# A change to a kernel

A Trainium2 kernel in raw Bass. Each change is traced through the code before it is run; then its result is given, and at the end why.

## The inputs

The reference program's inputs, by name, type and shape:

~~~text
x: float32 [3125, 48]
src: int32 [100000]
dst: int32 [100000]
edge_attr_40: float32 [100000, 40]
edge_type_8: int32 [100000]
edge_weight: float32 [100000]
edge_weight1: float32 [100000, 1]
node_type_119: int32 [3125]
node_vec: float32 [3125]
L0_gnn_Wq: float32 [4, 48, 48]
L0_gnn_gq: float32 [4, 48]
L0_gnn_bq: float32 [4, 48]
L0_gnn_Wk: float32 [4, 48, 48]
L0_gnn_gk: float32 [4, 48]
L0_gnn_bk: float32 [4, 48]
L0_gnn_Wm: float32 [4, 48, 48]
L0_gnn_Wu: float32 [4, 96, 48]
L0_gnn_go: float32 [4, 48]
L0_gnn_bo: float32 [4, 48]
L0_gnn_F1W: float32 [40, 48]
L0_gnn_F1b: float32 [48]
L0_gnn_F2W: float32 [48, 48]
L0_gnn_F2b: float32 [48]
L0_gnn_gn: float32 [48]
L0_gnn_bn: float32 [48]
L0_gnn_emb: float32 [119, 32]
L0_gnn_adapt: float32 [32, 32]
L3_gnn_weight1: float32 [8, 48, 48]
L3_gnn_weight2: float32 [8, 48, 48]
L3_gnn_bias1: float32 [48]
L3_gnn_bias2: float32 [48]
~~~

## The kernel

This version passes the check below. Parts that the changes do not touch are left out, as marked.

~~~python
import math
from contextlib import ExitStack
import numpy as np
import concourse.bass as bass
import concourse.mybir as mybir
F32 = mybir.dt.float32
BF16 = mybir.dt.bfloat16
F16 = mybir.dt.float16
I32 = mybir.dt.int32
ALU = mybir.AluOpType
ACT = mybir.ActivationFunctionType
X = mybir.AxisListType.X
P = 128
N = 3125
E = 100000
H = 48
RBF = 40
# ... lines 18 to 20 left out
NB = -(-N // P)
TAIL = N - (NB - 1) * P
EP = 125
ET = E // EP
PAIRS = NB * NB
G = 4
T = -(-(E // P + PAIRS + (G - 1) * NB) // (4 * G)) * (4 * G)
NG = T // G
PAD = 48
CW, W, NORM, SL, DL, GIDX = 50, 51, 52, 53, 54, 55
GATES = 56
RW = GATES + H
META = GATES - CW
# ... lines 34 to 40 stand in the diff
FIRST = 2048
SW = H + 1
SPB = 10
CHUNK = 50
ROW = 2 * P * NB
HOT = 3
CAP = 60.0
class Chain:
    def __init__(self, engine, sem, base=0):
        self.engine, self.sem, self.base, self.n = engine, sem, base, 0
    def note(self, instruction):
        self.n += 1
        instruction.then_inc(self.sem, 1)
    def step(self, instruction):
        self.note(instruction)
        self.engine.wait_ge(self.sem, self.base + self.n)
def sort_edges(nc, mem, io):
    KT = 20
    RT = 8
# ... lines 60 to 62 left out
    RSLOTS = 4
    STEPS = 18
    READ = RT + 1
    FR = 12
    with ExitStack() as ctx:
        def sb(name, shape, dt):
            return ctx.enter_context(nc.sbuf_tensor(name, shape, dt))
        def ps(name, shape, dt=F32):
            return ctx.enter_context(nc.psum_tensor(name, shape, dt))
        def sem(name):
            return ctx.enter_context(nc.semaphore(name))
        sblk = sb("sblk", [EP, ET], F32)
        dblk = sb("dblk", [EP, ET], F32)
# ... lines 76 to 82 left out
        def sb(name, shape, dt):
            return inner.enter_context(nc.sbuf_tensor(name, shape, dt))
# ... lines 85 to 91 left out
        turn = sb("turn", [EP, ET], F32)
# ... lines 93 to 99 left out
        tiles = sb("tiles", [NB, NB], F32)
        ends = sb("ends", [NB, NB], F32)
        rows = sb("rows", [NB, 1], F32)
        before = sb("before", [NB, 1], F32)
        base = sb("base", [NB, NB], F32)
# ... lines 105 to 109 left out
        counts = sb("counts", [NB, NB], F32)
# ... lines 111 to 132 left out
        def inner_ps(name, shape, dt=F32):
            return inner.enter_context(nc.psum_tensor(name, shape, dt))
# ... lines 135 to 138 left out
        with nc.Block() as block:
            @block.sync
            def _(sp):
# ... lines 142 to 146 left out
                whole = mem["REC"].rearrange("(p k r) w -> p k r w", p=P, r=FR)
                for k in range(T // FR):
                    sp.dma_start(whole[:, k], fill[:]).then_inc(s_filled, 16)
# ... lines 150 to 153 left out
                sp.wait_ge(s_filled, 16 * (T // FR) + 128)
            @block.gpsimd
            def _(pool):
# ... lines 157 to 160 left out
                nc.gpsimd.iota(iota25[:], [[1, NB]], base=0, channel_multiplier=0,
                               allow_small_or_imprecise_dtypes=True).then_inc(s_const, 1)
# ... lines 163 to 316 left out
                    ch.step(v.tensor_copy(mem["pair"][:, a:a + w], pair_ps[:, c, 0:w]))
                    ch.step(v.tensor_copy(mem["sblk_t"][:, a:a + w], sb_ps[:, c, 0:w]))
        inner.close()
        def sb(name, shape, dt):
            return ctx.enter_context(nc.sbuf_tensor(name, shape, dt))
        rec = sb("rec", [EP, RSLOTS, RT, RW], F32)
# ... lines 323 to 327 left out
        places = sb("places", [NB, 2, RT, 2, NB], F32)
        part = sb("part", [EP, RT, 2, NB], F32)
# ... lines 330 to 336 left out
        place = sb("place", [EP, RSLOTS, RT], I32)
# ... lines 338 to 342 left out
        s_zero = sem("s_zero")
        s_ea = [sem(f"s_ea{b}") for b in range(RSLOTS)]
        s_scat = [sem(f"s_scat{b}") for b in range(RSLOTS)]
        s_hot = sem("s_hot")
        s_meta = sem("s_meta")
        s_turned = sem("s_turned")
# ... lines 349 to 361 left out
        turned = [ps(f"turned{b}", [NB, RT, P], BF16) for b in range(2)]
# ... lines 363 to 367 left out
        with nc.Block() as block:
# ... lines 369 to 423 left out
            def _(pe):
                def lists(n, slot, first):
                    b = slot % 2
                    pe.wait_ge(s_hot, n * 2 + 2)
# ... lines 428 to 435 left out
                    last.then_inc(s_turned, 1)
                def filters(n, slot, first):
                    pe.wait_ge(s_eat[slot], loaded(n, slot, 16, RSLOTS))
                    pe.sem_inc(s_tick, 1)
# ... lines 440 to 443 left out
                def starts(n, slot, first):
                    pe.wait_ge(s_evac, n + 1)
                    pe.sem_inc(s_tick, 1)
# ... lines 447 to 463 left out
            def _(dve):
# ... lines 465 to 468 left out
                dve.wait_ge(s_zero, 1)
                def hots(n, slot, first):
                    b = slot % 2
                    cols = bass.ds(n * RT, RT)
                    iota = iota25[:].unsqueeze(1).to_broadcast([EP, RT, NB])
                    v.tensor_tensor(ohc[:, b], dblk[:, cols].unsqueeze(2).to_broadcast([EP, RT, NB]), iota,
                                    ALU.is_equal)
                    v.tensor_copy(keyp[:, b], key[:, cols]).then_inc(s_hot, 1)
                    v.tensor_tensor(ohb[:, b], sblk[:, cols].unsqueeze(2).to_broadcast([EP, RT, NB]), iota,
                                    ALU.is_equal).then_inc(s_hot, 1)
                def ranks(n, slot, first):
# ... lines 480 to 482 left out
                    if not first:
                        dve.wait_ge(s_scat[slot], loaded(n, slot, 16 * RT, RSLOTS) - 16 * RT)
                    v.tensor_copy(rec[:, slot, :, CW:GATES], meta[:, cols]).then_inc(s_meta, 1)
# ... lines 486 to 503 left out
                    dve.sem_inc(s_place, 1)
                    assert ch.n == STEPS, ch.n
                def weigh(n, slot, first):
                    dve.wait_ge(s_gate, n + 1)
                    v.tensor_tensor(rec[:, slot, :, GATES:RW], gate[:],
                                    meta[:, bass.ds(n * RT, RT), 0:1].to_broadcast([EP, RT, H]), ALU.mult
                                    ).then_inc(s_gated, 1)
                in_turns(dve, [(hots, 0), (ranks, 1), (weigh, 1)], RSLOTS, RSTEPS)
                ch = Chain(dve, s_dve2, RSTEPS * STEPS)
                place2 = mem["place2"][:]
                lane, tile = pos2[:].bitcast(I32), keyf[:].bitcast(I32)
                ch.step(v.tensor_copy(place2, pos2[:]))
                ch.note(v.tensor_scalar(lane, place2, P - 1, 2, ALU.bitwise_and, ALU.logical_shift_left))
                ch.step(v.tensor_scalar(tile, place2, 7, G - 1, ALU.logical_shift_right, ALU.bitwise_and))
# ... lines 518 to 520 left out
def constants(nc, mem):
    with nc.sbuf_tensor("diff", [P, P], F32) as diff, nc.semaphore("s_diff") as s_diff, \
            nc.semaphore("s_made") as s_made, nc.Block() as block:
        @block.gpsimd
        def _(pool):
            nc.gpsimd.iota(diff[:], [[1, P]], base=0, channel_multiplier=-1,
                           allow_small_or_imprecise_dtypes=True).then_inc(s_diff, 1)
            for name in ("iota", "iota_bf"):
                nc.gpsimd.iota(mem[name][:], [[1, P]], base=0, channel_multiplier=0,
                               allow_small_or_imprecise_dtypes=True).then_inc(s_diff, 1)
        @block.vector
        def _(dve):
            dve.wait_ge(s_diff, 3)
            for name in ("ident_bf", "ident_hf", "ident"):
                nc.vector.tensor_scalar(mem[name][:], diff[:], 0.0, None, ALU.is_equal).then_inc(s_made, 1)
            nc.vector.tensor_scalar(mem["upper"][:], diff[:], 0.0, None, ALU.is_gt).then_inc(s_made, 1)
            nc.vector.tensor_scalar(mem["lower"][:], diff[:], 0.0, None, ALU.is_lt).then_inc(s_made, 1)
            nc.vector.tensor_scalar(mem["apart"][:], diff[:], 0.0, -BIG, ALU.not_equal, ALU.mult).then_inc(s_made, 1)
# ... lines 539 to 571 stand in the diff
                ch = Chain(dve, s_tab)
# ... lines 573 to 579 stand in the diff
                ch.note(v.tensor_scalar(mem["fresh"][:], mem["goes_on"][:], 0.0, -2 * BIG, ALU.is_equal, ALU.mult))
                ch.step(v.tensor_tensor(upto[:], sblk_g[0:1].unsqueeze(1).to_broadcast([1, NB, NG]),
# ... lines 582 to 597 stand in the diff
                                               by_group(sblk)[:, :, 0], ALU.mult, ALU.add))
                blk2 = mem["blk2"][:]
                ch.step(v.tensor_scalar(blk2, blk2, float(NB - 1), None, ALU.min))
                ch.note(v.tensor_scalar(sums_at[:], blk2, float(SPB), float(512 - SPB * SW), ALU.is_ge, ALU.mult))
                ch.step(v.tensor_scalar(bank[:], blk2, float(2 * SPB), float(512 - SPB * SW), ALU.is_ge, ALU.mult))
                ch.step(v.tensor_tensor(sums_at[:], sums_at[:], bank[:], ALU.add))
# ... lines 604 to 610 stand in the diff
        hd = room.sb("hd", [P, SLOTS, G, P], BF16)
# ... lines 612 to 654 stand in the diff
                        act.wait_ge(s_sums, n - 1)
                    nc.scalar.copy(hs_wide[:, b % 2], turned[:, b, :, 2]).then_inc(s_wide, 1)
                def weighted(n, b, first):
                    act.wait_ge(s_hot, n + 1)
                    for j in range(G):
# ... lines 660 to 676 stand in the diff
                    pe.wait_ge(s_hot, n + 1)
                    if past(n, 2):
                        pe.wait_ge(s_turned, n - 1)
                    for j in range(G):
                        nc.tensor.transpose(ptr[b % 2][:, j, 0], hd[:, b, j], mem["ident_bf"][:])
                        last = nc.tensor.transpose(ptr[b % 2][:, j, 1], turned[:, b, j, 2], mem["ident_bf"][:])
                    last.then_inc(s_ptr, 1)
# ... lines 684 to 706 stand in the diff
                                               ALU.is_equal)
                    last.then_inc(s_hs, 1)
                def destinations(n, b, first):
# ... lines 710 to 731 stand in the diff
    mem = {}
    mem["REC"] = dram("REC", [T * P, RW])
    mem["REC_G"] = mem["REC"].rearrange("(g p r) w -> g p (r w)", p=P, r=G)
    mem["REC2"] = dram("REC2", [T2 * P, META - 2])
    mem["REC2_G"] = mem["REC2"].rearrange("(g p r) w -> g p (r w)", p=P, r=G)
    mem["META"] = dram("META", [EP, ET, META])
# ... lines 738 to 744 stand in the diff
        mem[name] = nc.alloc_sbuf_tensor("m_" + name, shape, dt)
    return mem
def early(nc, ctx, mem, tiles):
    for name, shape, dt in tiles:
        mem[name] = ctx.enter_context(nc.sbuf_tensor("m_" + name, shape, dt, side="right"))
def numbers(mem, n, a, b):
    return mem["REC_G"][bass.ds(n, 1)].rearrange("g p (j w) -> p (g j) w", w=RW)[:, :, a:b]
class Room:
    def __init__(self, nc, ctx, prefix):
        self.nc, self.ctx, self.prefix, self.sems = nc, ctx, prefix, []
        ctx.callback(self.clear)
    def sb(self, name, shape, dt=F32):
        return self.ctx.enter_context(self.nc.sbuf_tensor(self.prefix + name, shape, dt))
    def ps(self, name, shape, dt=F32):
        return self.ctx.enter_context(self.nc.psum_tensor(self.prefix + name, shape, dt))
    def sem(self, name):
        self.sems.append(self.nc.alloc_semaphore(self.prefix + name))
        return self.sems[-1]
# ... lines 763 to 765 left out
def in_turns(engine, stages, slots=2, count=NG):
    most = max(lag for _, lag in stages)
    def turn(n, slot):
        for stage, lag in stages:
            if isinstance(n, int):
                if 0 <= n - lag < count:
                    stage(n - lag, (n - lag) % slots, n - lag < slots)
            else:
                stage(n - lag, (slot - lag) % slots, False)
# ... lines 775 to 782 left out
def laps(engine, stages, slots=12, count=NG):
    most = max(lag for _, lag in stages)
    assert most < slots and count % slots == 0
    def turn(n, slot, lap):
        for stage, lag in stages:
            if isinstance(n, int):
                if 0 <= n - lag < count:
                    stage(n - lag, (n - lag) % slots, (n - lag) // slots)
            else:
                stage(n - lag, (slot - lag) % slots, lap if slot >= lag else lap - 1)
# ... lines 793 to 800 left out
def loaded(n, slot, each, slots):
    return each * (n // slots) + each if isinstance(n, int) else (each // slots) * (n - slot) + each
def past(n, count):
    return not isinstance(n, int) or n >= count
# ... lines 805 to 820 left out
def norm(nc, dve, ch, sc, out, x, g=None, b=None):
# ... lines 822 to 854 left out
def turn_nodes(nc, pe, x, w, banks, s_turned, s_copied, ident):
    for q in range(-(-NB // 4)):
# ... lines 857 to 860 left out
        last.then_inc(s_turned, 1)
# ... lines 862 to 868 left out
    for name, shape, dt in (("h", [P, NB, H], F32), ("x", [P, NB, H], F32), ("mult", [P, NB], F32),
                            ("logm", [P, NB], F32), ("sums", [P, NB, SW], F32),
                            ("rows", [P, 2 + 2 * LAYERS, H], F32),
                            ("nothing", [1, P], F32), ("zeros", [1, SPB * SW], F32)):
        mem[name] = nc.alloc_sbuf_tensor("m_" + name, shape, dt)
# ... lines 874 to 879 left out
        room = Room(nc, ctx, "i_")
# ... lines 881 to 887 left out
        s_zero, s_z, s_x, s_w, s_ei = (room.sem(n) for n in ("s_zero", "s_z", "s_x", "s_w", "s_ei"))
        s_turned, s_copied, s_ej, s_dve, s_clip, s_log = (
            room.sem(n) for n in ("s_turned", "s_copied", "s_ej", "s_dve", "s_clip", "s_log"))
# ... lines 891 to 929 left out
            def _(act):
                act.wait_ge(s_clip, 1)
                nc.scalar.activation(mem["logm"][:], clipped[:], ACT.Ln).then_inc(s_log, 1)
                copy_turned(nc, act, eiT, GD, banks, s_turned, s_copied)
# ... lines 934 to 950 left out
                v.tensor_scalar(clipped[:], mem["mult"][:], 1.0, None, ALU.max).then_inc(s_clip, 1)
                dve.wait_ge(s_x, 32)
                ch.note(v.tensor_tensor(gd[:, :, 0:H], mem["x"][:], per_node(mem["mult"][:], H), ALU.mult))
                ch.note(v.tensor_copy(gd[:, :, 80], mem["mult"][:]))
# ... lines 955 to 963 left out
    _, values = nc.values_load_multi_w_load_instructions(
        mem["where"][0:1, bass.ds(n * WHERE, WHERE)], engines=[nc.tensor.engine], min_val=0,
        max_val=(NB - 1) * (DW * FIRST + SW3),
        skip_runtime_bounds_check_because="tile_tables works them out from blocks below NB")
    return values
def first_places(pe, mem, values):
    first = pe.snap(values[0] >> 11)
    at = [v.with_bounds(min_val=0, max_val=(NB - 1) * DW) for v in (first, *values[1:])]
    for j in range(2):
        for base in mem["table_d_at"]:
# ... lines 974 to 978 left out
        for base in mem["table_d_at"]:
            pe.to_reg(at[j] * 2 + base)
    for base in mem["table_s_at"]:
# ... lines 982 to 984 left out
    _, values = nc.values_load_multi_w_load_instructions(
        mem["spot"][0:1, bass.ds(n * G, G)], engines=[nc.tensor.engine], min_val=0, max_val=3 * 512 - SW,
        skip_runtime_bounds_check_because="tile_tables works them out from blocks below NB")
# ... lines 988 to 990 left out
        last = nc.tensor.matmul(out, hot, table[k][:, bass.ds(at, w)], start=(k == 0), stop=(k == 2))
# ... lines 992 to 994 left out
        last = nc.tensor.matmul(sums[:, c, 0:SPB * SW], mem["nothing"][:], mem["zeros"][:], start=True, stop=False,
                                skip_group_check=True)
# ... lines 997 to 1003 left out
        ch.step(v.tensor_copy(mem["sums"][:, c * SPB:c * SPB + n], sums[:, c, 0:n * SW].rearrange(
            "p (c w) -> p c w", w=SW)))
def gate_pass(nc, mem):
    SLOTS = 12
    KEPT = 4
    with ExitStack() as ctx:
        room = Room(nc, ctx, "g_")
        rec = room.sb("rec", [P, SLOTS, G, RW - CW])
# ... lines 1012 to 1026 left out
        sums = [room.ps(f"sums{b}", [P, 512]) for b in range(2)]
# ... lines 1028 to 1031 left out
            def _(sp):
                def load(n, b, lap):
                    if past(n, SLOTS):
                        sp.wait_ge(s_msg, n - (SLOTS - 1))
                    sp.dma_start(rec[:, b], numbers(mem, n, CW, RW)).then_inc(s_in[b], 16)
                    if past(n, SLOTS):
                        sp.wait_ge(s_agg, n - (SLOTS - 1))
                    sp.dma_start(hot[:, b].rearrange("p g k c -> p (g k c)"),
                                 mem["OHT"][bass.ds(n, 1)].rearrange("g p w -> p (g w)")).then_inc(s_in[b], 16)
                laps(sp, [(load, 0)], SLOTS)
# ... lines 1042 to 1122 left out
                add_groups(nc, dve, ch, mem, parts, mem["goes_on"][:])
def after_gate(nc, mem):
    with ExitStack() as ctx:
        room = Room(nc, ctx, "ag_")
# ... lines 1127 to 1131 left out
            def _(act):
                norm_root(nc, act, sc, 1)
            @block.vector
            def _(dve):
                v = nc.vector
                ch = Chain(dve, s_dve)
                ch.step(v.tensor_scalar(total[:], mem["sums"][:, :, H], 1e-8, None, ALU.max))
                ch.step(v.reciprocal(total[:], total[:]))
                ch.step(v.tensor_tensor(mem["h"][:], mem["sums"][:, :, 0:H], per_node(total[:], H), ALU.mult))
                ch.step(v.tensor_tensor(mem["h"][:], mem["h"][:], mem["x"][:], ALU.add))
                norm(nc, dve, ch, sc, mem["h"][:], mem["h"][:], mem["rows"][:, 0], mem["rows"][:, 1])
def attention_tables(nc, mem, io, layer):
    with ExitStack() as ctx:
        room = Room(nc, ctx, f"t{layer}_")
        hT = room.sb("hT", [H, NB * P])
        w = room.sb("w", [H, 2 * H])
        rows = room.sb("rows", [P, 4, H])
# ... lines 1149 to 1152 left out
        s_w, s_dve, s_turned, s_copied, s_qk = (room.sem(n) for n in ("s_w", "s_dve", "s_turned", "s_copied", "s_qk"))
# ... lines 1154 to 1158 left out
            def _(sp):
                sp.dma_start(w[:, 0:H], io["L0_gnn_Wq"][layer]).then_inc(s_w, 16)
                sp.dma_start(w[:, H:2 * H], io["L0_gnn_Wk"][layer]).then_inc(s_w, 16)
                for k, name in enumerate(("gq", "bq", "gk", "bk")):
                    sp.dma_start(rows[:, k], io["L0_gnn_" + name][layer].partition_broadcast(P)).then_inc(s_w, 16)
            @block.scalar
            def _(act):
                copy_turned(nc, act, hT, H, banks, s_turned, s_copied)
                norm_root(nc, act, sc, 1)
                norm_root(nc, act, sc, 2)
            @block.tensor
            def _(pe):
                turn_nodes(nc, pe, mem["h"], H, banks, s_turned, s_copied, mem["ident"][:])
                pe.wait_ge(s_copied, QUADS)
                pe.wait_ge(s_w, 96)
                for c in range(NB):
                    last = nc.tensor.matmul(qk[:, c // 5, (c % 5) * 2 * H:(c % 5 + 1) * 2 * H],
                                            hT[:, c * P:(c + 1) * P], w[:], start=True, stop=True)
                last.then_inc(s_qk, 1)
# ... lines 1178 to 1197 left out
    SLOTS = 12
    KEPT = 4
    with ExitStack() as ctx:
        room = Room(nc, ctx, f"s{layer}_")
        rec = room.sb("rec", [P, SLOTS, G, SW])
# ... lines 1203 to 1225 left out
        sums = room.ps("sums", [P, 512])
# ... lines 1227 to 1230 left out
            def _(sp):
                def load(n, b, lap):
                    if past(n, SLOTS):
                        sp.wait_ge(s_raw, n - (SLOTS - 1))
                    sp.dma_start(rec[:, b], numbers(mem, n, 0, SW)).then_inc(s_in[b], 16)
                    if past(n, SLOTS):
                        sp.wait_ge(s_agg, n - (SLOTS - 1))
                    sp.dma_start(hot[:, b].rearrange("p g k c -> p (g k c)"),
                                 mem["OHT"][bass.ds(n, 1)].rearrange("g p w -> p (g w)")).then_inc(s_in[b], 16)
                laps(sp, [(load, 0)], SLOTS)
# ... lines 1241 to 1333 left out
                def products(n, b, lap):
                    dve.wait_ge(s_key, n + 1)
                    v.tensor_tensor(prod[:], key[:], gotq[b % 2][:], ALU.mult).then_inc(s_prod, 1)
# ... lines 1337 to 1359 left out
            def _(act):
                act.wait_ge(s_scale, 1)
                nc.scalar.activation(scale, scale, ACT.Exp).then_inc(s_exp, 1)
# ... lines 1363 to 1373 left out
                ch.step(v.tensor_tensor(scale[:, 0], scale[:, 0], mem["goes_on"][:], ALU.mult))
# ... lines 1375 to 1377 left out
def add_groups(nc, dve, ch, mem, parts, carry):
    v = nc.vector
    last = []
    for w in range(SW):
        ch.note(v.tensor_tensor_scan(parts[:, w], carry, parts[:, w], 0.0, ALU.mult, ALU.add))
        if w % 6 == 2 and len(last) < NB:
            c = len(last)
            _, at = nc.values_load_multi_w_load_instructions(
                mem["last"][0:1, c:min(c + G, NB)], engines=[dve.engine], min_val=0, max_val=NG - 1,
                skip_runtime_bounds_check_because="tile_tables counts the groups of a block")
            last += list(at)
    dve.wait_ge(ch.sem, ch.base + ch.n)
    for c in range(NB):
        ch.note(v.tensor_copy(mem["sums"][:, c], parts[:, :, bass.ds(last[c], 1)].rearrange("p w o -> p (w o)")))
    dve.wait_ge(ch.sem, ch.base + ch.n)
def update(nc, mem, io, layer):
    with ExitStack() as ctx:
        room = Room(nc, ctx, f"u{layer}_")
# ... lines 1396 to 1403 left out
        s_w, s_dve, s_turned, s_copied, s_turned2, s_copied2, s_mean, s_m, s_mc, s_z = (
            room.sem(n) for n in ("s_w", "s_dve", "s_turned", "s_copied", "s_turned2", "s_copied2", "s_mean", "s_m",
# ... lines 1406 to 1410 left out
        with nc.Block() as block:
            @block.sync
            def _(sp):
                sp.dma_start(wm[:], io["L0_gnn_Wm"][layer]).then_inc(s_w, 16)
                sp.dma_start(wu[:], io["L0_gnn_Wu"][layer].rearrange("(k p) n -> p k n", p=H)).then_inc(s_w, 16)
            @block.scalar
            def _(act):
                copy_turned(nc, act, hT, H, banks, s_turned, s_copied)
                copy_turned(nc, act, mT, H, banks, s_turned2, s_copied2)
                for q in range(QUADS):
                    n = min(4, NB - 4 * q) * P
                    act.wait_ge(s_m, q + 1)
                    nc.scalar.copy(aT[:, 4 * q * P:4 * q * P + n], mbank[q % 2][:, 0:n]).then_inc(s_mc, 1)
                norm_root(nc, act, sc, 1)
# ... lines 1425 to 1445 left out
            def _(dve):
                v = nc.vector
                ch = Chain(dve, s_dve)
                ch.step(v.tensor_scalar(den[:], mem["sums"][:, :, H], 1e-10, None, ALU.add))
                ch.step(v.reciprocal(den[:], den[:]))
                v.tensor_tensor(mean[:], mem["sums"][:, :, 0:H], per_node(den[:], H), ALU.mult).then_inc(s_mean, 1)
# ... lines 1452 to 1462 left out
        room = Room(nc, ctx, f"r{k}_")
# ... lines 1464 to 1467 left out
            def _(act):
                norm_root(nc, act, sc, 1)
            @block.vector
            def _(dve):
                ch = Chain(dve, s_dve)
                ch.step(nc.vector.tensor_tensor(mem["x"][:], mem["x"][:], add, ALU.add))
                norm(nc, dve, ch, sc, out, mem["x"][:])
def propagate(nc, mem, half, steps, degrees, chunks):
    SLOTS = 3
# ... lines 1477 to 1479 left out
    SIDE = P // 2
# ... lines 1481 to 1485 left out
    with ExitStack() as ctx:
        room = Room(nc, ctx, f"p{half}_")
# ... lines 1488 to 1491 left out
        add = room.sb("add", [P, EVEN * P])
# ... lines 1493 to 1495 left out
        s_row = [room.sem(f"s_row{u}") for u in range(SLOTS)]
        s_held = [room.sem(f"s_held{r}") for r in range(len(HELD))]
        s_used, s_f, s_dve, s_deg, s_root, s_x, s_up, s_back, s_sum = (
            room.sem(n) for n in ("s_used", "s_f", "s_dve", "s_deg", "s_root", "s_x", "s_up", "s_back", "s_sum"))
        s_tick = room.sem("s_tick")
        s_chunk = [room.sem(f"s_chunk{b}") for b in range(2)]
        s_second = [room.sem(f"s_second{b}") for b in range(2)]
        moved = nodes(mem["sums"][0:EP])
        numbers_of = [moved[:, b * CHUNK * META:(b + 1) * CHUNK * META].rearrange("p (t w) -> p t w", w=META)
                      for b in range(2)]
# ... lines 1506 to 1512 stand in the diff
            n = len(blocks(q, 0)) * P
            return slice(0, P if len(blocks(q, 1)) else SIDE), slice(q * 512, q * 512 + n), n
        with nc.Block() as block:
            @block.sync
            def _(sp):
                with sp.Fori(0, rounds) as k:
                    for m, s in enumerate(PASSING):
                        sp.wait_ge(s_used, k * len(PASSING) + m + 1)
                        sp.dma_start(row[:, m % SLOTS], rows[s, :, half]).then_inc(s_row[m % SLOTS], 16)
            @block.gpsimd
            def _(pool):
# ... lines 1524 to 1530 left out
                for n in range(len(chunks)):
# ... lines 1532 to 1535 left out
                    pool.sem_inc(s_tick, 1)
                    for t in range(CHUNK):
                        nc.gpsimd.indirect_dma_start(
                            out=mem["REC2"], out_offset=bass.IndirectOffsetOnAxis(ap=places_of[b][:, t:t + 1], axis=0),
                            in_=numbers_of[b][:, t, NORM - CW:META], in_offset=None).then_inc(s_second[b], 16)
# ... lines 1541 to 1543 left out
            def _(pe):
# ... lines 1545 to 1551 left out
                pe.sem_inc(s_used, SLOTS)
                def products(k, s):
# ... lines 1554 to 1556 left out
                    else:
                        m = PASSING.index(s)
                        source = row[:, m % SLOTS]
                        pe.wait_ge(s_row[m % SLOTS], k * (16 * LAPS) + 16 * (m // SLOTS) + 16)
# ... lines 1561 to 1563 left out
                    for q in range(FOURS):
                        for odd in range(2):
                            n = len(blocks(q, odd))
                            if n:
                                at = (8 * q + odd) * P
# ... lines 1569 to 1577 left out
                with pe.Fori(0, rounds) as k:
                    for s in range(NB):
                        products(k, s)
                    for g, own in enumerate(HALVES):
                        pe.wait_ge(s_up, k * FOURS + own[-1] // 8 + 1)
                        pe.sem_inc(s_tick, 1)
                        for odd in range(2):
                            at = odd * SIDE
# ... lines 1586 to 1591 left out
            def _(act):
                for r, s in enumerate(HELD):
                    act.dma_start(held[:, r], rows[s, :, half]).then_inc(s_held[r], 16)
                def take_back(k):
                    for g, own in enumerate(HALVES):
                        for odd in range(2):
                            n = len(own[odd::2])
                            act.wait_ge(s_back, k * BACKS + 2 * g + odd + 1)
                            nc.scalar.copy(feats[:, own[odd]:own[odd] + 2 * n - 1:2, 0:H],
                                           back[:, g, odd, 0:n * H].rearrange("p (c w) -> p c w", w=H)).then_inc(s_f, 1)
# ... lines 1602 to 1610 left out
            def _(dve):
# ... lines 1612 to 1621 left out
                for odd in range(2):
                    for q in range(FOURS):
                        n = len(blocks(q, odd)) * P
                        if n:
                            dve.wait_ge(s_x, odd * FOURS + q + 1)
# ... lines 1627 to 1681 left out
        room = Room(nc, ctx, "q_")
# ... lines 1683 to 1688 left out
        s_w, s_turned, s_copied, s_h1, s_h1c, s_h2, s_h2c, s_out = (
            room.sem(n) for n in ("s_w", "s_turned", "s_copied", "s_h1", "s_h1c", "s_h2", "s_h2c", "s_out"))
# ... lines 1691 to 1694 left out
            def _(sp):
                sp.dma_start(w1[:], io["L3_gnn_weight1"].rearrange("r i j -> i r j")).then_inc(s_w, 16)
                sp.dma_start(w2[:], io["L3_gnn_weight2"].rearrange("r i j -> i r j")).then_inc(s_w, 16)
                sp.dma_start(b1[:], io["L3_gnn_bias1"].rearrange("(p o) -> p o", o=1)).then_inc(s_w, 16)
                sp.wait_ge(s_h2c, RELS)
                sp.dma_start(mem["H2"].rearrange("(c p) w -> p c w", p=P), h2[:]).then_inc(s_out, 16)
                sp.wait_ge(s_out, 16)
# ... lines 1702 to 1739 left out
            def _(dve):
                for r in range(RELS):
                    dve.wait_ge(s_h2, r + 1)
                    for c in range(3):
                        n = min(SPB, NB - c * SPB)
                        last = nc.vector.tensor_copy(h2[:, c * SPB:c * SPB + n, r * H:(r + 1) * H],
                                                     h2p[r % 2][:, c, 0:n * H].rearrange("p (c w) -> p c w", w=H))
                    last.then_inc(s_h2c, 1)
def relation_pass(nc, mem):
    SLOTS = 6
    with ExitStack() as ctx:
        room = Room(nc, ctx, "l_")
        rec = room.sb("rec", [P, SLOTS, G, GATES - NORM])
# ... lines 1753 to 1757 left out
        s_msg, s_agg, s_dve, s_zero, s_tick = (room.sem(n) for n in ("s_msg", "s_agg", "s_dve", "s_zero", "s_tick"))
        sums = room.ps("sums", [P, 3, 512])
        table = mem["H2"].rearrange("n (r w) -> (n r) w", w=H)
        with nc.Block() as block:
            @block.sync
            def _(sp):
                def load(n, b, lap):
                    if past(n, SLOTS):
                        sp.wait_ge(s_msg, n - (SLOTS - 1))
                    sp.dma_start(rec[:, b], mem["REC2_G"][bass.ds(n, 1)].rearrange("g p (j w) -> p (g j) w", w=META - 2)).then_inc(s_in[b], 16)
                laps(sp, [(load, 0)], SLOTS, NG2)
            @block.gpsimd
            def _(pool):
                def rows(n, b, lap):
# ... lines 1772 to 1774 left out
                    pool.sem_inc(s_tick, 1)
# ... lines 1776 to 1783 left out
            def _(pe):
                def add(n, b, lap):
                    pe.wait_ge(s_msg, n + 1)
                    at = spots(nc, mem, n)
# ... lines 1788 to 1793 left out
            def _(dve):
                v = nc.vector
                v.memset(msg[:], 0.0).then_inc(s_zero, 1)
                dve.wait_ge(s_zero, 1)
                def messages(n, b, lap):
# ... lines 1799 to 1802 left out
                    ch.note(v.tensor_tensor(oh[:, b], mem["iota"][:].unsqueeze(1).to_broadcast([P, G, P]),
                                            rec[:, b, :, DL - NORM:DL - NORM + 1].to_broadcast([P, G, P]), ALU.is_equal))
# ... lines 1805 to 1807 left out
                    dve.sem_inc(s_msg, 1)
# ... lines 1809 to 1812 left out
def finish(nc, mem, io, out):
    with ExitStack() as ctx:
        room = Room(nc, ctx, "f_")
        b2 = room.sb("b2", [P, H])
        result = room.sb("result", [P, NB, H])
        s_w, s_dve, s_done, s_out = (room.sem(n) for n in ("s_w", "s_dve", "s_done", "s_out"))
        sc = NormScratch(room)
        body = (NB - 1) * P
        with nc.Block() as block:
            @block.sync
            def _(sp):
                sp.dma_start(b2[:], io["L3_gnn_bias2"].partition_broadcast(P)).then_inc(s_w, 16)
                sp.wait_ge(s_done, 1)
                sp.dma_start(out[0:body].rearrange("(c p) f -> p c f", p=P), result[:, 0:NB - 1]).then_inc(s_out, 16)
                sp.dma_start(out[body:N], result[0:TAIL, NB - 1]).then_inc(s_out, 16)
                sp.wait_ge(s_out, 32)
            @block.scalar
            def _(act):
                norm_root(nc, act, sc, 1)
            @block.vector
            def _(dve):
                v = nc.vector
                ch = Chain(dve, s_dve)
                dve.wait_ge(s_w, 16)
                ch.step(v.tensor_tensor(mem["h"][:], mem["sums"][:, :, 0:H], per_feature(b2[:]), ALU.add))
                ch.step(v.scalar_tensor_tensor(mem["x"][:], mem["h"][:], 0.0, mem["x"][:], ALU.max, ALU.add))
                norm(nc, dve, ch, sc, result[:], mem["x"][:])
                dve.sem_inc(s_done, 1)
def gnn_stack(nc, io, out):
    mem = scratch(nc)
    constants(nc, mem)
    with ExitStack() as ctx:
# ... lines 1845 to 1851 stand in the diff
        start_nodes(nc, mem, io, tables)
        gate_pass(nc, mem)
        after_gate(nc, mem)
        for layer in range(LAYERS):
            attention_tables(nc, mem, io, layer)
            attention_pass(nc, mem, layer)
            update(nc, mem, io, layer)
# ... lines 1859 to 1870 left out
def kernel(**inputs):
    import concourse.bacc as bacc
    from concourse.bass_utils import run_bass_kernel_spmd
    nc = bacc.Bacc("TRN2", target_bir_lowering=False, num_devices=1)
    arrays, io = {}, {}
    for name in INS:
        a = np.ascontiguousarray(inputs[name])
        arrays["in_" + name] = a
        io[name] = nc.dram_tensor("in_" + name, a.shape, mybir.dt.from_np(a.dtype), kind="ExternalInput").ap()
    turned = np.ascontiguousarray(arrays["in_edge_attr_40"].reshape(EP, ET, RBF).transpose(2, 1, 0))
# ... lines 1881 to 1886 left out
~~~

## The check

Each version is built for the chip and then run in the instruction-level simulator with its race detector on. The run must end, and the outputs must be finite and agree with the reference within bounds. A version can fail by a data race, a semaphore race, a deadlock, NaN or inf, wrong values, a read of memory that it has not written, or a refusal by the build. The simulator fills memory that was never written with NaN and refuses most reads of bytes that still belong to an earlier tile. The race detector takes semaphore waits and drains, with what follows from them, as order. Queue order serves between TensorE's matmuls and transposes, except in the row-tile case below; on another engine it does not order a compute instruction's write after an earlier compute instruction's read, whatever the distance. It also counts as data races, when nothing orders them, two engines on one PSUM bank and 32-partition quadrant, reads included; two matmuls from different row tiles of one tiling mode into one bank and quadrant; and two Pool instructions in which different Q7 cores both read or both write the same 16 partitions, the cores being counted from each operand's start partition. A wait on an engine's compute instruction covers its earlier compute instructions. Most reads of SBUF or PSUM bytes last written under another tensor's name are refused, padding included.

## Change 1, to the kernel above

~~~diff
--- before.py
+++ after.py
@@ -34,7 +34,7 @@
 BIG = 2.0 ** 100
 DW = 98
 SW3 = 49
-SPARE = 4 * G
+KEEP = 64
 T2 = -(-(E // P + NB) // (6 * G)) * (6 * G)
 NG2 = T2 // G
 WHERE = G
@@ -539,33 +539,26 @@
             nc.vector.memset(mem["cap"][:], CAP).then_inc(s_made, 1)
             dve.wait_ge(s_made, 7)
 def tile_tables(nc, mem):
-    for name, shape, dt in (("where", [1, NG * WHERE], I32), ("spot", [1, T2], I32), ("goes_on", [P, NG], F32),
+    for name, shape, dt in (("where", [1, NG * WHERE], I32), ("row_at", [1, NG * G], I32), ("spot", [1, T2], I32), ("goes_on", [P, NG], F32),
                             ("fresh", [P, NG], F32), ("last", [1, NB], I32)):
         mem[name] = nc.alloc_sbuf_tensor("m_" + name, shape, dt)
     with ExitStack() as ctx:
         def sb(name, shape, dt=F32):
             return ctx.enter_context(nc.sbuf_tensor(name, shape, dt))
-        is_last = sb("is_last", [1, T])
-        spare = sb("spare", [1, T])
-        real = sb("real", [1, T])
-        entry = sb("entry", [1, T])
+        odd = sb("odd", [1, T])
+        odd_i = sb("odd_i", [1, T], I32)
         dblk = sb("dblk_t", [1, T])
         sblk = sb("sblk_c", [1, T])
         sums_at = sb("sums_at", [1, T2])
         bank = sb("bank", [1, T2])
         upto = sb("upto", [1, NB, NG])
         groups = sb("groups", [1, NB])
-        s_iota = ctx.enter_context(nc.semaphore("s_iota"))
         s_tab = ctx.enter_context(nc.semaphore("s_tab"))
         pair = mem["pair"][0:1, :]
         where = mem["where"][:].rearrange("o (g k) -> o g k", k=WHERE)
         def by_group(row):
             return row[:].rearrange("o (g j) -> o g j", j=G)
         with nc.Block() as block:
-            @block.gpsimd
-            def _(pool):
-                nc.gpsimd.iota(spare[:], [[0, T // SPARE], [1, SPARE]], base=NB * ROW, channel_multiplier=0,
-                               allow_small_or_imprecise_dtypes=True).then_inc(s_iota, 1)
             @block.vector
             def _(dve):
                 v = nc.vector
@@ -573,7 +566,6 @@
                 ch.note(v.memset(mem["keep"][:, 0:1], 0.0))
                 ch.note(v.tensor_tensor(mem["keep"][:, 1:T], mem["pair"][:, 1:T], mem["pair"][:, 0:T - 1],
                                         ALU.is_equal))
-                ch.note(v.memset(is_last[:], 0.0))
                 sblk_g = mem["sblk_t"][:].rearrange("p (g j) -> p g j", j=G)[:, :, 0]
                 ch.note(v.memset(mem["goes_on"][:, 0:1], 0.0))
                 ch.step(v.tensor_tensor(mem["goes_on"][:, 1:NG], sblk_g[:, 1:NG], sblk_g[:, 0:NG - 1], ALU.is_equal))
@@ -582,16 +574,16 @@
                                         mem["iota"][0:1, 0:NB].unsqueeze(2).to_broadcast([1, NB, NG]), ALU.is_le))
                 ch.step(v.tensor_reduce(groups[:], upto[:], X, ALU.add))
                 ch.step(v.tensor_scalar(mem["last"][:], groups[:], 1.0, None, ALU.subtract))
+                ch.note(v.tensor_copy(odd_i[:], mem["sblk_t"][0:1, :]))
+                ch.step(v.scalar_tensor_tensor(dblk[:], mem["sblk_t"][0:1, :], -float(NB), pair, ALU.mult, ALU.add))
+                ch.note(v.tensor_scalar(sblk[:], mem["sblk_t"][0:1, :], 1.0, float(KEEP), ALU.max, ALU.mult))
+                ch.step(v.tensor_scalar(odd_i[:], odd_i[:], 1, None, ALU.bitwise_and))
+                ch.step(v.tensor_copy(odd[:], odd_i[:]))
+                row_at = mem["row_at"][:].rearrange("o (g j) -> o g j", j=G)
+                ch.step(v.scalar_tensor_tensor(odd[:], odd[:], float(NB), dblk[:], ALU.mult, ALU.add))
+                ch.note(v.tensor_copy(row_at[:, :, 1:G], by_group(odd)[:, :, 1:G]))
+                ch.step(v.tensor_tensor(row_at[:, :, 0], by_group(odd)[:, :, 0], by_group(sblk)[:, :, 0], ALU.add))
                 ch.step(v.tensor_scalar(sblk[:], mem["sblk_t"][0:1, :], float(NB - 1), None, ALU.min))
-                ch.step(v.tensor_tensor(is_last[:, 0:T - 1], pair[:, 1:T], pair[:, 0:T - 1], ALU.not_equal))
-                ch.step(v.scalar_tensor_tensor(real[:], pair, float(PAIRS), is_last[:], ALU.is_lt, ALU.mult))
-                dve.wait_ge(s_iota, 1)
-                ch.step(v.scalar_tensor_tensor(entry[:], sblk[:], float(ROW - NB), pair, ALU.mult, ALU.add))
-                ch.step(v.tensor_tensor(entry[:], entry[:], spare[:], ALU.subtract))
-                ch.step(v.tensor_tensor(entry[:], entry[:], real[:], ALU.mult))
-                ch.step(v.tensor_tensor(entry[:], entry[:], spare[:], ALU.add))
-                ch.step(v.tensor_copy(mem["entry"][:], entry[:]))
-                ch.step(v.scalar_tensor_tensor(dblk[:], mem["sblk_t"][0:1, :], -float(NB), pair, ALU.mult, ALU.add))
                 ch.step(v.tensor_scalar(where[:, :, 1:G], by_group(dblk)[:, :, 1:G], float(DW), None, ALU.mult))
                 ch.step(v.tensor_scalar(sblk[:], sblk[:], float(SW3), None, ALU.mult))
                 ch.step(v.scalar_tensor_tensor(where[:, :, 0], by_group(dblk)[:, :, 0], float(DW * FIRST),
@@ -604,7 +596,8 @@
                 ch.step(v.scalar_tensor_tensor(sums_at[:], blk2, float(SW), sums_at[:], ALU.mult, ALU.add))
                 ch.step(v.tensor_copy(mem["spot"][:], sums_at[:]))
 def adjacency(nc, mem):
-    SLOTS = 4
+    SLOTS = 6
+    SUMS = 3
     with ExitStack() as ctx:
         room = Room(nc, ctx, "a_")
         rec = room.sb("rec", [P, SLOTS, G, META])
@@ -612,43 +605,48 @@
         hs_wide = room.sb("hs_wide", [P, 2, G, P])
         hd_weighted = room.sb("hd_weighted", [P, 2, G, P])
         turned = room.sb("turned", [P, SLOTS, G, HOT, P], BF16)
-        acc = room.sb("acc", [P, SLOTS * G, 2 * P])
+        acc = room.sb("acc", [P, 2, 2 * NB, P])
         ptr = [room.ps(f"ptr{b}", [P, G, 2, P], BF16) for b in range(2)]
-        sums = [room.ps(f"sums{b}", [P, G, 2 * P]) for b in range(2)]
-        s_rec, s_oht, s_out = ([room.sem(f"{name}{b}") for b in range(SLOTS)] for name in ("s_rec", "s_oht", "s_out"))
+        sums = [room.ps(f"sums{b}", [P, G, 2 * P]) for b in range(SUMS)]
+        s_rec, s_oht = ([room.sem(f"{name}{b}") for b in range(SLOTS)] for name in ("s_rec", "s_oht"))
         s_second = room.sem("s_second")
         s_weighted = room.sem("s_weighted")
-        s_hs, s_wide, s_hot, s_ptr, s_sums, s_turned, s_acc, s_init = (
-            room.sem(n) for n in ("s_hs", "s_wide", "s_hot", "s_ptr", "s_sums", "s_turned", "s_acc", "s_init"))
-        def store(engine, tiles):
-            def stage(n, b, first):
-                _, at = nc.values_load_multi_w_load_instructions(
-                    mem["entry"][0:1, bass.ds(n * G + tiles[0], len(tiles))], engines=[engine.engine], min_val=0,
-                    max_val=NB * ROW + SPARE - 1,
-                    skip_runtime_bounds_check_because="tile_tables takes them from pairs and spare places")
-                for k, j in enumerate(tiles):
-                    engine.wait_ge(s_acc, n * G + (j + 1))
-                    place = mem["ADJ"][bass.ds(at[k], ROW)].rearrange("(p h d) c -> p h d c", p=P, h=2)
-                    engine.dma_start(place[:, :, 0], acc[:, b * G + j].rearrange("p (h c) -> p h c", h=2)
-                                     ).then_inc(s_out[b], 16)
-            return stage
+        s_hs, s_wide, s_hot, s_ptr, s_sums, s_turned, s_acc = (
+            room.sem(n) for n in ("s_hs", "s_wide", "s_hot", "s_ptr", "s_sums", "s_turned", "s_acc"))
+        s_zero, s_row, s_kept = (room.sem(n) for n in ("s_zero", "s_row", "s_kept"))
         with nc.Block() as block:
             @block.gpsimd
             def _(pool):
+                nc.gpsimd.memset(acc[:].rearrange("p h k c -> p (h k c)"), 0.0).then_inc(s_zero, 1)
                 nc.gpsimd.dma_start(mem["META"], mem["meta"][:]).then_inc(s_second, 16)
                 nc.gpsimd.dma_start(mem["PLACE2"], mem["place2"][:]).then_inc(s_second, 16)
+                pool.wait_ge(s_zero, 1)
+                pool.sem_inc(s_kept, 1)
+                whole = mem["ADJ"].rearrange("(s p h d) c -> s p h d c", s=NB, p=P, h=2)
+                for s in range(NB):
+                    _, last = nc.values_load_multi_w_load_instructions(
+                        mem["last"][0:1, s:s + 1], engines=[pool.engine], min_val=0, max_val=NG - 1,
+                        skip_runtime_bounds_check_because="tile_tables counts the groups of a block")
+                    pool.wait_ge(s_acc, last[0] * G + G)
+                    nc.gpsimd.dma_start(whole[s], acc[:, :, (s % 2) * NB:(s % 2 + 1) * NB]).then_inc(s_row, 16)
+                    pool.wait_ge(s_row, 16 * (s + 1))
+                    pool.sem_inc(s_kept, 1)
                 pool.wait_ge(s_second, 32)
             @block.sync
             def _(sp):
-                in_turns(sp, [(store(sp, (0, 1, 2, 3)), 0)], SLOTS)
+                def load(n, b, first):
+                    if not first:
+                        sp.wait_ge(s_weighted, n - (SLOTS - 1))
+                    sp.dma_start(rec[:, b], numbers(mem, n, CW, GATES)).then_inc(s_rec[b], 16)
+                def store_turned(n, b, first):
+                    sp.wait_ge(s_turned, n + 1)
+                    sp.dma_start(mem["OHT"][bass.ds(n, 1)].rearrange("g p c -> p (g c)"),
+                                 turned[:, b].rearrange("p g k c -> p (g k c)")).then_inc(s_oht[b], 16)
+                in_turns(sp, [(load, 0), (store_turned, 4)], SLOTS)
                 for b in range(SLOTS):
-                    sp.wait_ge(s_out[b], 16 * G * NG // SLOTS)
+                    sp.wait_ge(s_oht[b], 16 * NG // SLOTS)
             @block.scalar
             def _(act):
-                def load(n, b, first):
-                    if not first:
-                        act.wait_ge(s_weighted, n - 3)
-                    act.dma_start(rec[:, b], numbers(mem, n, CW, GATES)).then_inc(s_rec[b], 16)
                 def widen(n, b, first):
                     act.wait_ge(s_hs, n + 1)
                     if past(n, 2):
@@ -660,17 +658,12 @@
                         last = nc.scalar.activation(hd_weighted[:, b % 2, j], hd[:, b, j], ACT.Copy,
                                                     scale=rec[:, b, j, W - CW:W - CW + 1])
                     last.then_inc(s_weighted, 1)
-                def store_turned(n, b, first):
+                def take_turned(n, b, first):
                     act.wait_ge(s_ptr, n + 1)
                     if not first:
                         act.wait_ge(s_oht[b], loaded(n, b, 16, SLOTS) - 16)
                     nc.scalar.copy(turned[:, b, :, 0:2], ptr[b % 2][:]).then_inc(s_turned, 1)
-                    act.wait_ge(s_turned, n + 1)
-                    act.dma_start(mem["OHT"][bass.ds(n, 1)].rearrange("g p c -> p (g c)"),
-                                  turned[:, b].rearrange("p g k c -> p (g k c)")).then_inc(s_oht[b], 16)
-                in_turns(act, [(load, 0), (widen, 2), (weighted, 2), (store_turned, 3)], SLOTS)
-                for b in range(SLOTS):
-                    act.wait_ge(s_oht[b], 16 * NG // SLOTS)
+                in_turns(act, [(widen, 0), (weighted, 0), (take_turned, 1)], SLOTS)
             @block.tensor
             def _(pe):
                 def turn(n, b, first):
@@ -684,23 +677,25 @@
                 def products(n, b, first):
                     pe.wait_ge(s_wide, n + 1)
                     pe.wait_ge(s_weighted, n + 1)
-                    if past(n, 2):
-                        pe.wait_ge(s_acc, G * (n - 1))
+                    if past(n, SUMS):
+                        pe.wait_ge(s_acc, G * (n - (SUMS - 1)))
                     for j in range(G):
-                        nc.tensor.matmul(sums[b % 2][:, j, 0:P], turned[:, b, j, 2], hd[:, b, j], start=True, stop=True)
-                        last = nc.tensor.matmul(sums[b % 2][:, j, P:2 * P], hs_wide[:, b % 2, j],
+                        nc.tensor.matmul(sums[b % SUMS][:, j, 0:P], turned[:, b, j, 2], hd[:, b, j], start=True,
+                                         stop=True)
+                        last = nc.tensor.matmul(sums[b % SUMS][:, j, P:2 * P], hs_wide[:, b % 2, j],
                                                 hd_weighted[:, b % 2, j], start=True, stop=True)
                     last.then_inc(s_sums, 1)
                 in_turns(pe, [(turn, 0), (products, 0)], SLOTS)
             @block.vector
             def _(dve):
                 v = nc.vector
+                at = {}
                 def column(b, j, at):
                     return rec[:, b, j, at - CW:at - CW + 1]
                 def sources(n, b, first):
                     dve.wait_ge(s_rec[b], loaded(n, b, 16, SLOTS))
                     if not first:
-                        dve.wait_ge(s_sums, n - 3)
+                        dve.wait_ge(s_sums, n - (SLOTS - 1))
                         dve.wait_ge(s_oht[b], loaded(n, b, 16, SLOTS) - 16)
                     for j in range(G):
                         last = v.tensor_scalar(turned[:, b, j, 2], mem["iota_bf"][:], column(b, j, SL), None,
@@ -710,22 +705,29 @@
                     for j in range(G):
                         last = v.tensor_scalar(hd[:, b, j], mem["iota_bf"][:], column(b, j, DL), None, ALU.is_equal)
                     last.then_inc(s_hot, 1)
+                def rows(n, b, first):
+                    _, values = nc.values_load_multi_w_load_instructions(
+                        mem["row_at"][0:1, bass.ds(n * G, G)], engines=[dve.engine], min_val=0,
+                        max_val=KEEP * NB + 2 * NB - 1,
+                        skip_runtime_bounds_check_because="tile_tables works them out from blocks below NB")
+                    kept = dve.snap((values[0] >> 6) & 31).with_bounds(min_val=1, max_val=NB)
+                    first_row = dve.snap(values[0] - kept * KEEP)
+                    at[b] = kept, [v.with_bounds(min_val=0, max_val=2 * NB - 1) for v in (first_row, *values[1:])]
                 def add_up(j):
                     def stage(n, b, first):
+                        kept, places = at[b]
                         if j == 0:
+                            dve.wait_ge(s_kept, kept)
                             dve.wait_ge(s_sums, n + 1)
-                            if not first:
-                                dve.wait_ge(s_out[b], loaded(n, b, 16 * G, SLOTS) - 16 * G)
                         if j > 0 or past(n, 1):
                             dve.wait_ge(s_acc, n * G + j)
-                        slot = b * G + j
-                        v.scalar_tensor_tensor(acc[:, slot], acc[:, (slot - 1) % (SLOTS * G)],
-                                               mem["keep"][:, bass.ds(n * G + j, 1)], sums[b % 2][:, j],
+                        place = acc[:, :, bass.ds(places[j], 1)].rearrange("p h k c -> p h (k c)")
+                        v.scalar_tensor_tensor(place, place, mem["keep"][:, bass.ds(n * G + j, 1)],
+                                               sums[b % SUMS][:, j].rearrange("p (h c) -> p h c", h=2),
                                                ALU.mult, ALU.add).then_inc(s_acc, 1)
                     return stage
-                v.memset(acc[:, SLOTS * G - 1], 0.0).then_inc(s_init, 1)
-                dve.wait_ge(s_init, 1)
-                in_turns(dve, [(sources, 0), (add_up(0), 2), (destinations, 0), (add_up(1), 2), (add_up(2), 2), (add_up(3), 2)], SLOTS)
+                in_turns(dve, [(sources, 0), (rows, 2), (add_up(0), 2), (destinations, 0), (add_up(1), 2),
+                               (add_up(2), 2), (add_up(3), 2)], SLOTS)
 def scratch(nc):
     def dram(name, shape, dt=F32):
         return nc.dram_tensor(name, shape, dt, kind="Internal").ap()
@@ -738,7 +740,7 @@
     mem["PLACE2"] = dram("PLACE2", [EP, ET], I32)
     mem["OHT"] = dram("OHT", [NG, P, G * HOT * P], BF16)
     mem["H2"] = dram("H2", [NB * P, RELS * H])
-    mem["ADJ"] = dram("ADJ", [(NB + 2) * ROW, P])
+    mem["ADJ"] = dram("ADJ", [NB * ROW, P])
     for name, shape, dt in (("ident_bf", [P, P], BF16), ("ident_hf", [P, P], F16), ("ident", [P, P], F32),
                             ("apart", [P, P], BF16), ("upper", [P, P], F32), ("lower", [P, P], F32),
                             ("iota", [P, P], F32), ("iota_bf", [P, P], BF16), ("cap", [P, G], F32)):
@@ -1506,7 +1508,7 @@
         places_of = [moved[:, (2 * META + b) * CHUNK:(2 * META + b + 1) * CHUNK].bitcast(I32) for b in range(2)]
         acc = room.ps("acc", [P, FOURS, 512])
         back = room.ps("back", [P, 2, 2, 512])
-        rows = mem["ADJ"][0:NB * ROW].rearrange("(s p h d) c -> s p h (d c)", s=NB, p=P, h=2)
+        rows = mem["ADJ"].rearrange("(s p h d) c -> s p h (d c)", s=NB, p=P, h=2)
         def blocks(q, odd):
             return range(4 * q, min(4 * q + 4, ODD if odd else EVEN))
         def four(q):
@@ -1845,7 +1847,7 @@
         early(nc, ctx, mem, (("pair", [P, T], F32), ("sblk_t", [P, T], F32), ("meta", [EP, ET, META], F32),
                              ("place2", [EP, ET], I32), ("blk2", [1, T2], F32)))
         sort_edges(nc, mem, io)
-        early(nc, ctx, mem, (("keep", [P, T], F32), ("entry", [1, T], I32)))
+        early(nc, ctx, mem, (("keep", [P, T], F32),))
         tile_tables(nc, mem)
         adjacency(nc, mem)
     with ExitStack() as tables:
~~~

### Trace

**Step 1, inventory.**
- Constants: `SPARE` goes, `KEEP = 64` comes.
- `tile_tables`: `row_at` [1, NG*G] I32 is added. `is_last`, `spare`, `real`, `entry` and the Pool iota with `s_iota` go. `odd` and `odd_i` come, with seven DVE operations.
- `adjacency`: `SLOTS` 4 to 6, `SUMS = 3`. `acc` becomes [P, 2, 2*NB, P], and `sums` has three buffers. `s_out` and `s_init` go; `s_zero`, `s_row`, `s_kept` come.
- Pool now zeroes `acc` and stores 25 rows. SP loads `rec` and stores `turned` at lag 4. ACT keeps three stages, at lags 0, 0, 1.
- PE reuses sums at distance 3. DVE gets `rows` and accumulates in place.
- `ADJ` shrinks to NB*ROW rows, and the early `entry` goes.

**Step 2, sizes.** NB = 25. T: 781+625+75 = 1481, rounded up to 1488. NG = 372 = 62*6, so six slots divide it. PSUM: each `sums` is 4*256*4 = 4096 bytes, two banks, so three take six; two `ptr` of 4*2*128*2 = 2048 bytes take two. That is exactly eight banks. SBUF: `acc` is 51200 bytes, `turned` 18432, `hd` 6144, the two wide buffers 8192 and `rec` 576, about 84.5 KB. The visible tables beside them add roughly 65 KB. No sign of exhaustion in this room. Later rooms carry 5952 bytes more for `row_at`, and their totals are partly unseen.

**Step 3, does `row_at` decode?** At j = 0 the value is odd*25 + dblk + max(sblk,1)*64. The low part is at most 49, below 64. Block 0 gives kept 1, block 2 gives 2, block 24 gives 24. A padding group with block 25 and pair 625 would give 25+1600 = 1625, inside 1649, kept 25. `(values[0] >> 6) & 31` and the subtraction of `kept * KEEP` recover both parts. The lines filling `sblk_t` for padding are left out. The chain orders `odd_i`, `dblk` and `sblk` before use: each `note` is followed by a `step` whose wait counts it. `sblk` is overwritten by the min only after the `row_at[:, :, 0]` step. The bitwise operation has an int32 input and output.

**Step 4, can DVE overwrite a half that Pool still stores?** Pool posts `s_kept` = 1 after the memset, then s+2 after row s lands (`pool.wait_ge(s_row, 16 * (s + 1))`). Block 2 waits for 2, so row 0 is stored. Block 24 waits for 24, so row 22 is stored. In the other direction Pool waits for `last[0] * G + G`, where `last` is the final group with block at most s, and all its tiles are counted in `s_acc`. Neither side waits on the other's future: block s+1 needs only row s-1. This handshake holds. The address is also the old one: old entry s*ROW + d with p*50 + h*25, and `whole[s]` indexes the same p, h, d.

**Step 5, sums reuse.** Group 3 writes buffer 0 after `s_acc >= 4*(3-2) = 4`, so group 0 is read out. Group 371 waits for 4*369, which covers group 368. Distance three is right, and 6 is a multiple of both 2 and 3, so `b % SUMS` equals n mod 3 and `b % 2` equals n mod 2.

**Step 6, slot reuse by plain counts.** `load(n)` waits for `s_weighted` n-5, so weighted(n-6) is done, and DVE's earlier reads follow through `s_hot`. `sources(n)` waits for `s_sums` n-5, hence products(n-6). SP's `store_turned(n-4)` needs take_turned(n-4), whose record was loaded four turns earlier. take_turned(m) needs the store of m-6, issued at SP turn m-2. No cycle there.

**Step 7, slot reuse by `loaded`.** The three remaining waits are:
- `dve.wait_ge(s_rec[b], loaded(n, b, 16, SLOTS))`
- `dve.wait_ge(s_oht[b], loaded(n, b, 16, SLOTS) - 16)`
- ACT's wait on `s_oht[b]` in `take_turned`.

Do they scale with SLOTS = 6? `loaded` has two arms. For an int n: `each * (n // slots) + each`. For n = 0, 16; for n = 6, 32. Right.

For a loop variable: `(each // slots) * (n - slot) + each`. With four slots 16//4 = 4, and n-slot = 4k gives 16k+16, exact. With six slots 16//6 = 2, and n-slot = 6k gives 12k+16. The needed value is 16k+16, since each slot's DMA adds 16 per lap.

**Step 8, by hand for slot 0.**
- k = 1 (n = 6), if it takes the loop arm: wait 28, needed 32.
- k = 2: wait 40, needed 48.
- k = 3: wait 52, needed 64.
- k = 4 (n = 24): wait 64, needed 80. The four loads of n = 0, 6, 12, 18 already give 64.
- k = 30 (n = 180): wait 376, needed 496.

The first three cannot pass on whole increments alone, though the DMA page of the Trainium skill says that an intermediate count does not tell which bytes have landed. From k = 4 on, even whole increments do not hold the wait until the current load lands. The `s_oht` waits become 12k against 16k: at k = 4 it is 48 against 64, so the fourth store of the slot need not have finished reading `turned`.

**Step 9, does the loop arm run, and does anything else order the read?** The body of `in_turns` after `turn` is left out, but its `else` branch calls stages with a non-int n, and `loaded` and `past` test for it; 372 groups suit a hardware loop, 62 laps of which only the ends need be unrolled. For n = 24 DVE's other waits are `s_sums >= 19` and the `s_oht` one, about earlier groups. Neither follows from SP's load(24), which is merely issued after weighted(18). DVE's `column(b, j, SL)` can thus read `rec[:, 0]` while that DMA writes it. Likewise `sources` can overwrite `turned[:, b, j, 2]` under the OHT store. The waits in steps 4 to 6 do not supply the missing edge.

**Step 10, other users.** The sort keeps `RSLOTS` = 4, and 16*RT = 128 divides by four. `relation_pass` has six slots but uses `laps` with a lap argument. Only `adjacency` combines `loaded` with six slots. The final `sp.wait_ge(s_oht[b], 16 * NG // SLOTS)` is 992 = 16*62, exact, so nothing hangs at the end.

**Step 11, forecast.** The floor division in `loaded` weakens DMA completion waits on `rec` and `turned`. Waits that are too low do not block, so a hang is unlikely. Stale records could give wrong values, but an unordered DMA write against a DVE read is what the detector meets first. A semaphore complaint about a threshold between multiples of 16 is the second possibility. The expected failure is a data race in the adjacency loop.

Verdict before the run: it fails with a data race (chance of passing: 5 in 100).

### Result

The version failed with a semaphore race.

~~~text
SemaphoreRace: DVE (I-3919) waits for semaphore $149 a_s_rec0 >= 40, which can be met part-way through SP (I-2657) (incremented it to 48): on hardware the wait may pass before all of it has landed.
~~~

## Trying a fix

Steps 7 and 8 found it: DVE's `s_rec` wait of 40 is slot 0 at k = 2, where SP's third load reaches 48. Repair needs exact lap counts; `laps` supplies them for this wait and both `s_oht` waits, keeping six slots.

~~~diff
--- before.py
+++ after.py
@@ -659,10 +659,10 @@
                                                     scale=rec[:, b, j, W - CW:W - CW + 1])
                     last.then_inc(s_weighted, 1)
-                def take_turned(n, b, first):
+                def take_turned(n, b, lap):
                     act.wait_ge(s_ptr, n + 1)
-                    if not first:
-                        act.wait_ge(s_oht[b], loaded(n, b, 16, SLOTS) - 16)
+                    if past(n, SLOTS):
+                        act.wait_ge(s_oht[b], lap * 16)
                     nc.scalar.copy(turned[:, b, :, 0:2], ptr[b % 2][:]).then_inc(s_turned, 1)
-                in_turns(act, [(widen, 0), (weighted, 0), (take_turned, 1)], SLOTS)
+                laps(act, [(widen, 0), (weighted, 0), (take_turned, 1)], SLOTS)
             @block.tensor
             def _(pe):
@@ -693,9 +693,9 @@
                 def column(b, j, at):
                     return rec[:, b, j, at - CW:at - CW + 1]
-                def sources(n, b, first):
-                    dve.wait_ge(s_rec[b], loaded(n, b, 16, SLOTS))
-                    if not first:
+                def sources(n, b, lap):
+                    dve.wait_ge(s_rec[b], lap * 16 + 16)
+                    if past(n, SLOTS):
                         dve.wait_ge(s_sums, n - (SLOTS - 1))
-                        dve.wait_ge(s_oht[b], loaded(n, b, 16, SLOTS) - 16)
+                        dve.wait_ge(s_oht[b], lap * 16)
                     for j in range(G):
                         last = v.tensor_scalar(turned[:, b, j, 2], mem["iota_bf"][:], column(b, j, SL), None,
@@ -727,6 +727,6 @@
                                                ALU.mult, ALU.add).then_inc(s_acc, 1)
                     return stage
-                in_turns(dve, [(sources, 0), (rows, 2), (add_up(0), 2), (destinations, 0), (add_up(1), 2),
-                               (add_up(2), 2), (add_up(3), 2)], SLOTS)
+                laps(dve, [(sources, 0), (rows, 2), (add_up(0), 2), (destinations, 0), (add_up(1), 2),
+                           (add_up(2), 2), (add_up(3), 2)], SLOTS)
 def scratch(nc):
     def dram(name, shape, dt=F32):
~~~

Slot 0 at k = 2 now waits for 48, and both `s_oht` waits ask for 16 per earlier lap. The next increment of each semaphore follows the stage that waits, so the counts stay safe. `laps` accepts 372 groups in six slots with lags up to 2; its loop body is left out but likely serves the other passes alike. Risks are an extra lap register on DVE and a fault in the new accumulation that the early stop hid. A pass is more likely than not. Chance of passing: 77 in 100.

The patched version ran through, but was refused by a rule of the check.

~~~text
loaded_wait: it waits on a semaphore against a value that is loaded from memory and that nothing bounds; a chip waits for ever on a negative one: load it with value_load(min_val=, max_val=), which asserts them, or wait against max(value, 0): ['Pool_tmp_2334', 'Pool_tmp_2345', 'Pool_tmp_2356', 'Pool_tmp_2367', 'Pool_tmp_2378', 'Pool_tmp_2389', 'Pool_tmp_2400', 'Pool_tmp_2411', 'Pool_tmp_2422', 'Pool_tmp_2433', 'Pool_tmp_2444', 'Pool_tmp_24
~~~

### A second try, on top of the first

The first fault is gone: the patched version ran through, and a second fault that it hid shows. The rule `loaded_wait` objects to waits against a loaded value that nothing bounds. The message is cut, but every name printed is a `Pool_tmp` one. Change 1 brought `pool.wait_ge(s_acc, last[0] * G + G)`, once for each of 25 rows. Its load names `min_val=0, max_val=NG - 1`, but `skip_runtime_bounds_check_because` leaves out the check at run time, so the bounds are only claimed. A value below -1 would make the count negative, on which a chip waits for ever. The repair can assert the bounds, as `value_load` does. The other new wait on a loaded value, `dve.wait_ge(s_kept, kept)`, is limited by `& 31` to 0 through 31 and stays.

~~~diff
--- before.py
+++ after.py
@@ -625,8 +625,6 @@
                 whole = mem["ADJ"].rearrange("(s p h d) c -> s p h d c", s=NB, p=P, h=2)
                 for s in range(NB):
-                    _, last = nc.values_load_multi_w_load_instructions(
-                        mem["last"][0:1, s:s + 1], engines=[pool.engine], min_val=0, max_val=NG - 1,
-                        skip_runtime_bounds_check_because="tile_tables counts the groups of a block")
-                    pool.wait_ge(s_acc, last[0] * G + G)
+                    last = nc.gpsimd.value_load(mem["last"][0:1, s:s + 1], min_val=0, max_val=NG - 1)
+                    pool.wait_ge(s_acc, last * G + G)
                     nc.gpsimd.dma_start(whole[s], acc[:, :, (s % 2) * NB:(s % 2 + 1) * NB]).then_inc(s_row, 16)
                     pool.wait_ge(s_row, 16 * (s + 1))
~~~

`value_load` asserts that each row's group number lies in 0 through 371, so the smallest count is 4 and the largest 1488. The values, the waits and the row handshake stay as they ran. The risks are the exact form of the call, which no printed line uses, extra Pool registers for the assertions, and names past the cut that might belong to DVE's masked `kept`. The message itself recommends this call, which makes a pass likely. Chance of passing: 77 in 100.

The patched version passed the check.

The run confirms that both complaints are gone; it was not run on a chip. The exact lap counts cure the first fault and keep six slots. `value_load` asserts the bounds of the second wait. The try's guess about the left-out body of `laps` built and ran. `loaded` still rounds down wherever `slots` does not divide `each`, so it needs a guard.

## Why change 1 failed

Where a semaphore is meant to have one DMA in flight at a time, as each slot's is here, the wait threshold has to be the full completion count up to and including the transfer it waits for; steps 7 and 8 give the arithmetic. Before the change `SLOTS = 4` protected the `loaded` calls, because 16 // 4 * 4 is exactly 16.

A chip would be harmed. By the Trainium skill's DMA page, only the full 16 means that all data has landed. On lap 2 the wait of 40 could pass with only part of the new load in `rec`, and from lap 4 DVE could read `rec` before any of it arrives (not run).

The second rule: a count loaded from memory has to be bounded before an engine waits on it, since a chip waits for ever on a negative one. `min_val=0` with `skip_runtime_bounds_check_because` only claims the bound. Here the entry is a sum of comparison results minus 1, so it is never below -1 and the wait's count is never negative if the table is right. The assertion guards against a wrong one; with a right table the last patch leaves every count that Pool waits for as it was.

The trace in hindsight. Steps 7 and 8 found the first cause. The error is in step 11: "an unordered DMA write against a DVE read is what the detector meets first". It was assumed, without a check, that a threshold between multiples of 16 ranks below the overlap it permits.

Step 8 itself showed the order. The waits of 28, 40 and 52 fall inside an increment on laps 1 to 3 (whether lap 1 takes the loop arm stands in left-out lines), while whole increments fail to hold the wait only from lap 4. A DMA's 16 arrive from up to 16 engines, so the reported fault, on lap 2, comes two laps before the plain overlap that step 9 describes at n = 24.

Step 4 followed the handshake through `last[0] * G + G` and found it ordered, but did not ask what bounds the loaded value. The patched version needed that bound too.

Step 2 gives `rec` 576 bytes. `META` is 56 - 50 = 6, so it takes 6 * 4 * 6 * 4 = 576.

To carry over. When a slot count changes, recompute every DMA wait threshold in its loop form, integer division included. If it falls part-way through the increment of the transfer it waits for, forecast a semaphore race ahead of the data race that it also allows. A multiple of 16 that is below the needed count allows the data race too. For a wait on a loaded value, check also what bounds that value at run time.
